# A change to a kernel

A Trainium2 kernel in raw Bass. Each change is traced through the code before it is run; then its result is given, and at the end why.

## The inputs

The reference program's inputs, by name, type and shape:

~~~text
L0_attn_x: float32 [4, 512, 256]
L0_attn_Wx: float32 [512, 256]
L0_attn_Wz: float32 [512, 256]
L0_attn_WB: float32 [8192, 256]
L0_attn_WC: float32 [8192, 256]
L0_attn_Wdt: float32 [64, 256]
L0_attn_Wlam: float32 [64, 256]
L0_attn_Wth: float32 [4096, 256]
L0_attn_A_log: float32 [64]
L0_attn_Bn_w: float32 [128]
L0_attn_Cn_w: float32 [128]
L0_attn_B_bias: float32 [64, 128]
L0_attn_C_bias: float32 [64, 128]
L0_attn_Wout: float32 [256, 512]
L0_ffn_Wr: float32 [64, 256]
L0_ffn_Wg: float32 [64, 256, 96]
L0_ffn_Wu: float32 [64, 256, 96]
L0_ffn_Wd: float32 [64, 96, 256]
~~~

## The kernel

This version passes the check below. Parts that the changes do not touch are left out, as marked.

~~~python
from contextlib import ExitStack, nullcontext
import numpy as np
import concourse.bass as bass
from concourse import mybir
F32 = mybir.dt.float32
F32R = mybir.dt.float32r
I32, U32 = mybir.dt.int32, mybir.dt.uint32
ALU = mybir.AluOpType
ACT = mybir.ActivationFunctionType
AX_X = mybir.AxisListType.X
P = 128
BATCH, SEQ, D = 4, 512, 256
SG = 2
KD = D // P
NE, NI, TOPK = 64, 96, 8
TT = SEQ // P
RT = SG * TT
# ... lines 18 to 23 stand in the diff
NH, HP, NS = 64, 8, 128
NP = NH // 2
CL = 64
NC = SEQ // CL
DIN = NH * HP
KI = DIN // P
UN = 4
PW = 2 * HP
ROWW = 2 * SEQ + 32 * NC
BCW, THW = 4 * KD * P, KD * P
ATW = BCW + THW
EPS_LN, EPS_NORM = 1e-5, 1e-6
MAGIC = 12582912.0
TWO_PI = 6.283185
class Signal:
    def __init__(self, every, ctx, nc, name, ahead=0, unit=1):
        self.sem, self.first, self.unit = ctx.enter_context(nc.semaphore(name)), 1 + ahead, unit
        every.append(self)
    def at(self, n):
        return n * self.unit + self.first
# ... lines 44 to 51 left out
def build(nc, x_in, w_gu, w_down, w_router, w_att, w_x, w_z, w_dtl, w_dth, a_log, w_out, bias_in, norm_w_in,
          rank_in, ident_in, cst_in, out):
    with ExitStack() as ctx:
        signals = []
        def ev(name, ahead=0):
            return Signal(signals, ctx, nc, name, ahead)
        def arr(name):
            return Signal(signals, ctx, nc, name, unit=16)
        def soft(name):
            return Signal(signals, ctx, nc, name, ahead=-1, unit=16)
# ... lines 62 to 64 left out
        sb = sb_in(ctx)
# ... lines 66 to 68 left out
        xc, sq = sb("xc", [P, KD, SEQ]), sb("sq", [P, KD, SEQ])
        std, rstd = sb("std", [P, TT]), sb("rstd", [P, TT])
        eps_ln, eps_nm, magic, half_pi = (sb(n, [P, 1]) for n in ("eps_ln", "eps_nm", "magic", "half_pi"))
        mean_w = sb("mean_w", [P, P])
        ident = sb("ident", [P, P])
        wr_sb = sb("wr_sb", [P, KD, NE])
        CST = {}
        at_col = 0
        for n, w in (("shift_mask", SEQ), ("diag_mask", CL), ("last_row", 1), ("head_mask", 4),
                     ("chunk_mask", 2), ("one_hot", P + 6)):
            CST[n] = (at_col, w)
            at_col += w
        cst = sb("cst", [P, at_col])
        constant = lambda n: cst[:, CST[n][0]:CST[n][0] + CST[n][1]]
        one_hot = constant("one_hot")
        before, every = sb("before", [P, P], F32R), sb("every", [P, P], F32R)
        col = sb("col", [P, 2])
# ... lines 86 to 92 stand in the diff
        ic = [sb(f"ic{i}", [P, 1], U32) for i in range(2)]
        with ExitStack() as ffn_ctx:
            sb = sb_in(ffn_ctx)
            wgu = sb("wgu", [P, NE, KD, NI2])
            std1, rstd1 = sb("std1", [P, TT]), sb("rstd1", [P, TT])
            lmax, wsum, wrec = sb("lmax", [P, RT]), sb("wsum", [P, RT]), sb("wrec", [P, RT])
            top, slot8 = sb("top", [P, RT, TOPK]), sb("slot8", [P, RT, TOPK])
# ... lines 100 to 108 stand in the diff
            slot, nth, fourth = (sb(n, [P, RT * TOPK]) for n in ("slot", "nth", "fourth"))
            wd = [sb(f"wd{i}", [NI, D]) for i in range(NWD)]
            xgT = [sb(f"xgT{i}", [P, KD, P]) for i in range(2)]
            sg, hh = ([sb(f"{n}{i}", [P, NI]) for i in range(2)] for n in ("sg", "hh"))
            hT = [sb(f"hT{i}", [NI, P]) for i in range(2)]
            ys = [sb(f"ys{i}", [P, 4, D]) for i in range(NYS)]
            acc = [sb(f"acc{i}", [P, D]) for i in range(2)]
            with ExitStack() as route_ctx:
                sb = sb_in(route_ctx)
                xn1, xc1, sq1 = (sb(n, [P, KD, SEQ]) for n in ("xn1", "xc1", "sq1"))
# ... lines 119 to 124 stand in the diff
        sb = sb_in(attn_ctx)
        xbc = [sb(f"xbc{i}", [P, 4, SEQ]) for i in range(4)]
        rot = [sb(f"rot{i}", [P, 4, SEQ]) for i in range(2)]
        tmp = sb("tmp", [P, 4, SEQ])
        cs_sn = [sb(f"cs_sn{i}", [P, 2, SEQ]) for i in range(2)]
        ths, nfr = (sb(n, [P, SEQ]) for n in ("ths", "nfr"))
        sqt = sb("sqt", [P, 2, SEQ])
        sqs = sb("sqs", [P, 2, SEQ])
        btr = sb("btr", [P, 2, SEQ])
        x1 = sb("x1", [P, NH, TT, HP])
        rho = sb("rho", [P, NH, TT])
        x1p = [sb(f"x1p{i}", [P, P]) for i in range(4)]
        xwp = [sb(f"xwp{i}", [P, P]) for i in range(2)]
        st_in = bank[7][:, 256:512]
        st = sb("st", [P, 32 * NC])
        ysb = sb("ysb", [P, TT, DIN])
        decay_t = sb("decay_t", [P, NC, NP, 2])
# ... lines 142 to 145 left out
        wb_raw, th_raw = keep[:, 0:4, :].rearrange("p t d -> p (t d)"), sb("th_raw", [P, D])
        acc4, ykq = keep[:, 4:8, :], sb("ykq", [P, D])
# ... lines 148 to 158 left out
        dks = [xc[:, i, :] for i in range(2)]
        m1, own = sq[:, 0, :], sq[:, 1, :]
        cinv = sq[:, 0, 0:TT * NH].rearrange("p (t n) -> p t n", t=TT)
# ... lines 162 to 165 left out
        dth = rot[0][0:NH, 0, :]
        alpha = rot[0][0:NH, 1, :]
        alpha0 = rot[0][0:NH, 2, :]
        dect = rot[0][0:NH, 3, :]
        hrow = rot[1][0:NH, 0:3, :].rearrange("p a b -> p (a b)")[:, 0:ROWW]
        dtk = tmp[:, 0, :].rearrange("p (s t n) -> p s t n", s=2, t=TT)
        lamk = tmp[:, 1, :].rearrange("p (s t n) -> p s t n", s=2, t=TT)
        gam = tmp[:, 2, 0:TT * NH].rearrange("p (t n) -> p t n", t=TT)
        oml = tmp[:, 2, TT * NH:].rearrange("p (t n) -> p t n", t=TT)
        dlt = tmp[:, 3, 0:TT * NH].rearrange("p (t n) -> p t n", t=TT)
        coef = tmp[:, 3, TT * NH:].rearrange("p (t n) -> p t n", t=TT)
        silu_z = [sqt[:, 0, :], sqt[:, 1, :], sqs[:, 0, :], sqs[:, 1, :]]
        gated = rot[1]
        row_dram = nc.dram_tensor("row_dram", [NP, 2, ROWW], F32, kind="Internal").ap()
        rr_dram = [nc.dram_tensor(f"rr_dram{i}", [8, SEQ], F32, kind="Internal").ap() for i in range(2)]
        a_const, a_x = arr("a_const"), arr("a_x")
        a_wgu, a_out = arr("a_wgu"), arr("a_out")
# ... lines 183 to 189 stand in the diff
        e_lg, e_sub, e_ex, e_chain, e_mask, e_rank, e_tc, e_row = (
            ev(n) for n in "e_lg e_sub e_ex e_chain e_mask e_rank e_tc e_row".split())
        e_idx, e_owner, e_w8, e_xtT, e_xt = (ev(n) for n in "e_idx e_owner e_w8 e_xtT e_xt".split())
        e_xgT, e_xe, e_gu, e_sl, e_hh, e_hTm, e_hT, e_dn, e_ys = (
            ev(n) for n in "e_xgT e_xe e_gu e_sl e_hh e_hTm e_hT e_dn e_ys".split())
        e_cm, e_aT = ev("e_cm"), ev("e_aT")
        e_xo = ev("e_xo")
        def end_phase(e, n):
            e.drain().then_inc(e_phase.sem, 1)
            e.wait_ge(e_phase.sem, e_phase.at(5 * (n + 1)))
            e.nop(nofuse=True)
        def stream(s):
            if isinstance(s, int):
                return lambda k: xs[:, s, k, :]
            return lambda k: xs[:, bass.ds(s, 1), k, :].rearrange("p a t -> p (a t)")
        e_rb = ev("e_rb")
        LN_TILES = [(xc, sq, xn, xh, xl, std, rstd, bank[2], bank[3]),
                    (xc1, sq1, xn1, None, None, std1, rstd1, bank[4], bank[5])]
        def layernorm_pe(e, r, streams):
            runs = [(r + i, x) + LN_TILES[i] for i, x in enumerate(streams)]
            for r, x, xc, sq, xn, h, l, std, rstd, mb, vb in runs:
# ... lines 211 to 213 left out
            for r, x, xc, sq, xn, h, l, std, rstd, mb, vb in runs:
                e.wait_ge(e_sq.sem, e_sq.at(r + 1))
                for t in range(TT):
                    for k in range(KD):
                        ins = e.matmul(vb[:, t:t + 1], sq[:, k, t * P:(t + 1) * P], mean_w[:, 0:1], start=k == 0, stop=k == KD - 1)
                ins.then_inc(e_var.sem, 1)
            for r, x, xc, sq, xn, h, l, std, rstd, mb, vb in runs:
# ... lines 221 to 224 left out
        def layernorm_dve(e, r, streams, b=None):
            runs = [(r + i, x) + LN_TILES[i] for i, x in enumerate(streams)]
            for r, x, xc, sq, xn, h, l, std, rstd, mb, vb in runs:
                e.wait_ge(e_mean.sem, e_mean.at(r + 1))
                for k in range(KD):
                    ins = e.tensor_tensor(xc[:, k, :], x(k), mb[:, :], ALU.subtract)
                ins.then_inc(e_xc.sem, 1)
            for r, x, xc, sq, xn, h, l, std, rstd, mb, vb in runs:
                e.wait_ge(e_std.sem, e_std.at(r + 1))
                e.reciprocal(rstd[:, :], std[:, :]).then_inc(e_rstd.sem, 1)
            for r, x, xc, sq, xn, h, l, std, rstd, mb, vb in runs:
                e.wait_ge(e_rb.sem, e_rb.at(r + 1))
                for k in range(KD):
                    e.tensor_tensor(xn[:, k, 0:SEQ], xc[:, k, :], mb[:, :], ALU.mult).then_inc(e_xn.sem, 1)
            for r, x, xc, sq, xn, h, l, std, rstd, mb, vb in runs if b is not None else ():
                for k in range(KD):
                    e.wait_ge(e_xh.sem, e_xh.at(KD * b + k + 1))
                    e.tensor_tensor(l[:, k, :], xn[:, k, 0:SEQ], h[:, k, :].bitcast(F32), ALU.subtract).then_inc(e_xl.sem, 1)
        def layernorm_act(e, r, streams, b=None):
            runs = [(r + i, x) + LN_TILES[i] for i, x in enumerate(streams)]
            for r, x, xc, sq, xn, h, l, std, rstd, mb, vb in runs:
                e.wait_ge(e_xc.sem, e_xc.at(r + 1))
                e.activation(sq[:, :, :], xc[:, :, :], ACT.Square).then_inc(e_sq.sem, 1)
            for r, x, xc, sq, xn, h, l, std, rstd, mb, vb in runs:
                e.wait_ge(e_var.sem, e_var.at(r + 1))
                e.activation(std[:, :], vb[:, 0:TT], ACT.Sqrt, bias=eps_ln[:, 0:1]).then_inc(e_std.sem, 1)
            for r, x, xc, sq, xn, h, l, std, rstd, mb, vb in runs if b is not None else ():
# ... lines 252 to 258 stand in the diff
        xTb, gub, hTb, dnb, aTb = bank[0:2], bank[2:4], bank[4], bank[5:7], bank[7]
        half_streams = lambda h: [stream(h * SG + s) for s in range(SG)]
        per_half = lambda a, h, n: a[:, h * n:h * n + n] if isinstance(h, int) else a[:, bass.ds(h * n, n)]
        def route_pe(e, g, h, r):
            e.wait_ge(e_xt.sem, e_xt.at(4 * g))
            e.wait_ge(e_owner.sem, e_owner.at(g))
            layernorm_pe(e, r, half_streams(h))
            for s in range(SG):
                x = (xn, xn1)[s]
                e.wait_ge(e_xn.sem, e_xn.at(KD * (r + s + 1)))
                for t in range(TT):
                    for k in range(KD):
                        ins = e.matmul(lgb[:, (s * TT + t) * NE:(s * TT + t + 1) * NE], x[:, k, t * P:(t + 1) * P], wr_sb[:, k, :],
                                       start=k == 0, stop=k == KD - 1)
                ins.then_inc(e_lg.sem, 1)
            for p in range(4):
                x = (xn, xn1)[p // 2]
# ... lines 276 to 278 left out
                        ins = e.transpose(xtb[p][:, (t * KD + k) * P:(t * KD + k + 1) * P], x[:, k, c * P:(c + 1) * P], ident[:, :])
                ins.then_inc(e_xtT.sem, 1)
            e.wait_ge(e_mask.sem, e_mask.at(g + 1))
            e.matmul(rkb[:, :], before[:, :], chosen[:, :, :].rearrange("p t n -> p (t n)"), start=True, stop=False, skip_group_check=True)
            for t in range(RT - 1):
                n = RT - 1 - t
                e.matmul(rkb[:, (t + 1) * NE:].rearrange("p (t n) -> p t n", n=NE), every[:, :],
                         chosen[:, t, :].unsqueeze(1).to_broadcast([P, n, NE]), start=False, stop=t == RT - 2, skip_group_check=True)
            for t in range(RT):
                ins = e.matmul(cntb, every[:, :], chosen[:, t, :], start=t == 0, stop=t == RT - 1)
            ins.then_inc(e_rank.sem, 1)
            e.wait_ge(e_tc.sem, e_tc.at(g + 1))
            e.transpose(rowb, ecol[:, 0:1], ident[:, :]).then_inc(e_row.sem, 1)
        def route_act(e, g, h, r):
            layernorm_act(e, r, half_streams(h))
            e.wait_ge(e_sub.sem, e_sub.at(g + 1))
            e.activation(ex[:, :, :], lg[:, :, :], ACT.Exp).then_inc(e_ex.sem, 1)
# ... lines 296 to 302 stand in the diff
        def match_dve(e, g, h, i):
            k = i // 3
            if i % 3 == 0:
                slots = slot8[:, :, k:k + 1].to_broadcast([P, RT, NE])
                ins = e.tensor_tensor(ex[:, :, :], lg[:, :, :], slots, ALU.is_equal)
            elif i % 3 == 1:
                ins = e.scalar_tensor_tensor(ex[:, :, :], ex[:, :, :], 0.5, comb[:, :, :], ALU.mult, ALU.mult)
            else:
                ins = e.tensor_reduce(per_half(w8, h, RT)[:, :, k], ex[:, :, :], AX_X, ALU.add)
            ins.then_inc(e_mt.sem, 1)
            e.wait_ge(e_mt.sem, e_mt.at(g * 3 * TOPK + i + 1))
        def route_dve(e, g, h, r):
            n = [0]
            def step(ins, alone=False):
                ins.then_inc(e_chain.sem, 1)
                n[0] += 1
                e.wait_ge(e_chain.sem, e_chain.at(g * CHAIN + n[0]))
                if alone:
                    e.nop(nofuse=True)
            layernorm_dve(e, r, half_streams(h))
            logits = lgb[:, 0:RT * NE].rearrange("p (t n) -> p t n", t=RT)
            wide = lambda a: a[:, :].unsqueeze(2).to_broadcast([P, RT, NE])
            per_expert = lambda a: a[:, :].unsqueeze(1).to_broadcast([P, RT, NE])
            e.wait_ge(e_lg.sem, e_lg.at(SG * (g + 1)))
            step(e.tensor_reduce(lmax[:, :], logits, AX_X, ALU.max))
            e.tensor_tensor(lg[:, :, :], logits, wide(lmax), ALU.subtract).then_inc(e_sub.sem, 1)
            e.wait_ge(e_ex.sem, e_ex.at(g + 1))
            e.nop(nofuse=True)
            for t in range(RT):
                ins = e.max(top[:, t, :], ex[:, t, :])
            step(ins, True)
            for t in range(RT):
                ins = e.match_replace(rest[:, t, :], top[:, t, :], ex[:, t, :], -1.0)
            step(ins)
            e.tensor_scalar(chosen[:, :, :], rest[:, :, :], 0.0, None, ALU.is_lt).then_inc(e_mask.sem, 1)
            step(e.scalar_tensor_tensor(comb[:, :, :], rest[:, :, :], 0.0, ex[:, :, :], ALU.is_lt, ALU.mult))
            step(e.tensor_reduce(wsum[:, :], comb[:, :, :], AX_X, ALU.add))
            step(e.reciprocal(wrec[:, :], wsum[:, :]))
            step(e.tensor_tensor(comb[:, :, :], comb[:, :, :], wide(wrec), ALU.mult))
# ... lines 342 to 348 stand in the diff
                step(e.scalar_tensor_tensor(nblk[:, :], cntb, -float(P), rest0[:, :], ALU.add, ALU.add))
                step(e.tensor_scalar(nblk[:, :], nblk[:, :], 0.0, None, ALU.max))
                step(e.tensor_scalar(nblk[:, :], nblk[:, :], 1.0 / P, 0.5 - 1.0 / (2 * P), ALU.mult, ALU.add))
            step(e.tensor_scalar(nblk[:, :], nblk[:, :], MAGIC, None, ALU.add))
            step(e.tensor_scalar(nblk[:, :], nblk[:, :], -MAGIC, None, ALU.add))
            step(e.tensor_tensor_scan(cumb[:, :], col[:, 1:2].to_broadcast([P, NE]), nblk[:, :], 0.0, ALU.mult, ALU.add))
            if h == 0:
                step(e.scalar_tensor_tensor(rest0[:, :], nblk[:, :], -float(P), cntb, ALU.mult, ALU.add))
                step(e.tensor_scalar(limit[:, :], nblk[:, :], float(P), None, ALU.mult))
                step(e.tensor_scalar(full0[:, :], cumb[:, NE - 1:NE], 1.0, None, ALU.mult))
                step(e.tensor_tensor(base[:, :], cumb[:, :], nblk[:, :], ALU.subtract))
# ... lines 360 to 367 stand in the diff
                step(e.tensor_tensor(delta[:, :], cumb[:, :], nblk[:, :], ALU.subtract))
                step(e.scalar_tensor_tensor(base[:, :], part_of[:, :], float(P), rest0[:, :], ALU.mult, ALU.add))
                step(e.scalar_tensor_tensor(delta[:, :], delta[:, :], -1.0, part_of[:, :], ALU.add, ALU.subtract))
                step(e.tensor_scalar(base[:, :], base[:, :], 1.0, None, ALU.add))
                step(e.tensor_scalar(delta[:, :], delta[:, :], float(P), None, ALU.mult))
            ranks = rkb[:, :].rearrange("p (t n) -> p t n", t=RT)
            step(e.tensor_tensor(ex[:, :, :], ranks, per_expert(limit), ALU.is_ge))
            step(e.tensor_tensor(ex[:, :, :], ex[:, :, :], per_expert(delta), ALU.mult))
            step(e.tensor_tensor(lg[:, :, :], ranks, per_expert(base), ALU.add))
            step(e.tensor_tensor(lg[:, :, :], lg[:, :, :], ex[:, :, :], ALU.add))
            step(e.tensor_tensor(lg[:, :, :], lg[:, :, :], chosen[:, :, :].bitcast(F32), ALU.mult), True)
            for t in range(RT):
# ... lines 380 to 390 stand in the diff
                step(e.tensor_scalar(part[:, :], part[:, :], -MAGIC, None, ALU.add))
# ... lines 392 to 397 stand in the diff
                e.scalar_tensor_tensor(own0[:, :], ecol[:, :], float(NE), ecol[:, :], ALU.is_lt, ALU.mult).then_inc(e_tc.sem, 1)
            else:
                e.tensor_tensor(ecol[:, :], ecol[:, :], own0[:, :], ALU.max).then_inc(e_tc.sem, 1)
            for i in range(3 * TOPK if h == 0 else 0):
                match_dve(e, g, h, i)
                if i == 2:
                    owner_dve(e, g, h)
            if h == 1:
                owner_dve(e, g, h)
            e.nop(nofuse=True).then_inc(e_w8.sem, 1)
            assert n[0] <= CHAIN
            for _ in range(CHAIN - n[0]):
                e.sem_inc(e_chain.sem, 1)
        GI = {0: 0, 2: 1, 3: 2}
        def scattered(e, h, c):
            if h == 1:
                e.wait_ge(a_sc.sem, a_sc.at(RT * TOPK * (c + 1)))
            for i in range(2 if h == 0 else 0):
                e.wait_ge(a_sp[i].sem, a_sp[i].at(RT * TOPK // 2 * (c + 1)))
        def scatter_pool(e, g, t):
            h = g % NH2
            if t == 0:
                e.wait_ge(e_idx.sem, e_idx.at(g + 1))
                e.wait_ge(e_xt.sem, e_xt.at(4 * (g + 1)))
                e.wait_ge(a_zf[h].sem, a_zf[h].at(8 - 4 * h))
            for k in range(TOPK):
                c = (h * RT + t) * TOPK + k
                e.indirect_dma_start(xd[0:NRB * P, :] if h == 0 else xd, bass.IndirectOffsetOnAxis(idx[:, c:c + 1], 0), xt[h][:, t, :], None).then_inc((a_sp[k % 2] if h == 0 else a_sc).sem, 16)
# ... lines 426 to 449 stand in the diff
            e.wait_ge(e_xo.sem, e_xo.at(u))
            for m in range(KD):
                ins = e.transpose(aTb[:, m * P:(m + 1) * P], acc[u % 2][:, m * P:(m + 1) * P], ident[:, :])
            ins.then_inc(e_aT.sem, 1)
        def token_dve(e, g, t):
# ... lines 455 to 462 stand in the diff
            def owners(n):
                if part(n) is not None:
                    return [part(n) + i for i in range(4)]
                e.load(pe_regs, owner[0:1, listed(n):listed(n) + 4])
                return [e.snap(v, min_val=0, max_val=NE - 1) for v in pe_regs]
            def x_in_feature_rows(n):
                f = (B + n) // 4
                if n % 4 == 0:
                    e.wait_ge(a_xg[f % NXG].sem, a_xg[f % NXG].at(f // NXG + 1))
                if B + n >= 2:
                    e.wait_ge(e_xe.sem, e_xe.at(B + n - 1))
                for k in range(KD):
                    ins = e.transpose(xTb[n % 2][:, k * P:(k + 1) * P], xg[f % NXG][:, n % 4, k * P:(k + 1) * P], ident[:, :])
                ins.then_inc(e_xgT.sem, 1)
            def gate_up(n, v):
                e.wait_ge(e_xe.sem, e_xe.at(B + n + 1))
                if B + n >= 2:
                    e.wait_ge(e_hh.sem, e_hh.at(B + n - 1))
                for k in range(KD):
                    w = wgu[:, v, k, :] if isinstance(v, int) else wgu[:, bass.ds(v, 1), k, :].rearrange("p a c -> p (a c)")
                    ins = e.matmul(gub[n % 2][:, 0:NI2], xgT[n % 2][:, k, :], w, start=k == 0, stop=k == KD - 1)
                ins.then_inc(e_gu.sem, 1)
            def h_in_rows(n):
                e.wait_ge(e_hh.sem, e_hh.at(B + n + 1))
                e.wait_ge(e_hT.sem, e_hT.at(B + n))
                e.transpose(hTb[0:NI, 0:P], hh[n % 2][:, :], ident[:, :]).then_inc(e_hTm.sem, 1)
            def down(n):
                e.wait_ge(e_hT.sem, e_hT.at(B + n + 1))
                e.wait_ge(a_wd[n % NWD].sem, a_wd[n % NWD].at((B + n) // NWD + 1))
                if B + n >= 2:
                    e.wait_ge(e_ys.sem, e_ys.at(B + n - 1))
                e.matmul(dnb[n % 2][:, 0:D], hT[n % 2][:, :], wd[n % NWD][:, :], start=True, stop=True).then_inc(e_dn.sem, 1)
# ... lines 495 to 500 left out
            for n in range(LB + 2):
                if n + 1 < LB:
                    x_in_feature_rows(n + 1)
                if n < LB:
                    gate_up(n, v[n % 4])
                if 0 <= n - 1 < LB:
# ... lines 507 to 509 left out
                if n % 4 == 3 and n + 1 < LB:
# ... lines 511 to 516 left out
        def blocks_act(e, c):
            B = c * LB
            def feature_rows(n):
                e.wait_ge(e_xgT.sem, e_xgT.at(B + n + 1))
                if B + n >= 2:
                    e.wait_ge(e_gu.sem, e_gu.at(B + n - 1))
                e.activation(xgT[n % 2][:, :, :].rearrange("p k c -> p (k c)"), xTb[n % 2][:, 0:D], ACT.Copy).then_inc(e_xe.sem, 1)
            def gate(n):
                e.wait_ge(e_gu.sem, e_gu.at(B + n + 1))
                if B + n >= 2:
                    e.wait_ge(e_hh.sem, e_hh.at(B + n - 1))
                e.activation(sg[n % 2][:, :], gub[n % 2][:, 0:NI], ACT.Silu).then_inc(e_sl.sem, 1)
            def y_out(n):
                e.wait_ge(e_dn.sem, e_dn.at(B + n + 1))
                f = (B + n) // 4
                if n % 4 == 0:
                    e.wait_ge(a_ys[f % NYS].sem, a_ys[f % NYS].at(f // NYS))
                e.activation(ys[f % NYS][:, n % 4, :], dnb[n % 2][:, 0:D], ACT.Copy).then_inc(e_ys.sem, 1)
            feature_rows(0)
            for n in range(LB + 2):
                if n + 1 < LB:
                    feature_rows(n + 1)
                if n < LB:
# ... lines 540 to 542 left out
        def blocks_dve(e, c):
            B = c * LB
            def hidden(n):
                e.wait_ge(e_sl.sem, e_sl.at(B + n + 1))
                if B + n >= 2:
                    e.wait_ge(e_hTm.sem, e_hTm.at(B + n - 1))
                e.tensor_tensor(hh[n % 2][:, :], sg[n % 2][:, :], gub[n % 2][:, NI:NI2], ALU.mult).then_inc(e_hh.sem, 1)
            def hidden_rows(n):
                e.wait_ge(e_hTm.sem, e_hTm.at(B + n + 1))
                if B + n >= 2:
                    e.wait_ge(e_dn.sem, e_dn.at(B + n - 1))
                e.tensor_copy(hT[n % 2][:, :], hTb[0:NI, 0:P]).then_inc(e_hT.sem, 1)
            for n in range(LB + 2):
                if n < LB:
                    hidden(n)
                if 0 <= n - 1 < LB:
                    hidden_rows(n - 1)
                if 4 <= n < 4 + 3 * TOPK:
                    match_dve(e, NH2 * c + 1, 1, n - 4)
                i = n - NRB - LATE
                if 0 <= i and n < LB:
                    combine_dve(e, NH2 * c, i // TOPK, i % TOPK)
# ... lines 565 to 575 stand in the diff
            def owners(n):
                if part(n) is not None:
                    return [part(n) + i for i in range(4)]
                e.load(sp_regs[0:4], owner[0:1, listed(n):listed(n) + 4])
                return [e.snap(v, min_val=0, max_val=NE - 1) for v in sp_regs[0:4]]
            def load_x(q):
# ... lines 582 to 591 stand in the diff
                e.dma_start(xg[r % NXG][:, :, :].rearrange("p b d -> p (b d)"), by_four(xd, q)).then_inc(a_xg[r % NXG].sem, 16)
            def load_down(n, v):
                if B + n >= NWD:
                    e.wait_ge(e_dn.sem, e_dn.at(B + n - NWD + 1))
                e.dma_start(wd[n % NWD][:, :], w_down[v] if isinstance(v, int) else w_down[bass.ds(v, 1), :, :].rearrange("a i d -> (a i) d")).then_inc(a_wd[n % NWD].sem, 16)
            def store_y(q):
# ... lines 598 to 603 stand in the diff
            load_down(0, v[0])
            load_down(1, v[1])
            if c == 0:
                e.wait_ge(e_w8.sem, e_w8.at(NH2))
            load_x(0)
            load_x(1)
            for n in range(LB + 4):
                if n + 2 < LB:
                    if n % 4 == 2:
                        v = owners(n + 2)
# ... lines 614 to 621 stand in the diff
            blocks_pe(e, c)
            for t in range(RT if c else 0):
                token_pe(e, NH2 * c + 1, t)
        def ffn_act(e, c, r):
            for h in range(c, NH2):
                route_act(e, h + NH2 * c, h, h * SG + r)
            blocks_act(e, c)
        def ffn_dve(e, c, r):
            for h in range(c, NH2):
                route_dve(e, h + NH2 * c, h, h * SG + r)
            blocks_dve(e, c)
            for t in range(RT if c else 0):
                for k in range(TOPK):
                    combine_dve(e, NH2 * c + 1, t, k)
                token_dve(e, NH2 * c + 1, t)
        def ffn_pool(e, c):
            for t in range(RT if c == 0 else 0):
                scatter_pool(e, NH2 * c, t)
            e.sem_inc(e_sct.sem, 1)
# ... lines 641 to 643 left out
            e.sem_inc(e_sct.sem, 1)
# ... lines 645 to 648 left out
            if c == 0:
                for i in range(NYS):
                    e.wait_ge(a_ys[i].sem, a_ys[i].at((LB // 4 - i + NYS - 1) // NYS))
        def ffn_sp(e, c):
            for i in range(4):
                n = slice(i * NE // 4, (i + 1) * NE // 4)
# ... lines 655 to 658 left out
        e_gc, e_ic, e_az, e_tk, e_xst = (ev(n) for n in "e_gc e_ic e_az e_tk e_xst".split())
        a_gk = soft("a_gk")
        gathers = lambda b: isinstance(b, int)
        def index_pool(e, n, q, j, first):
            c = bass.ds(first + q, 1) if not isinstance(first + q, int) else slice(first + q, first + q + 1)
            e.tensor_copy(ic[j % 2][:, :], idx[:, c]).then_inc(e_ic.sem, 1)
            e.wait_ge(e_ic.sem, e_ic.at(n + 1))
            e.nop(nofuse=True)
        def gather_turn_pool(e, b, n, q, j):
            e.wait_ge(e_gc.sem, e_gc.at(n))
            e.nop(nofuse=True)
            index_pool(e, n, q, j, RT * TOPK + b * NP)
            e.indirect_dma_start(ykq[:, :], None, yd, bass.IndirectOffsetOnAxis(ic[j % 2][:, 0:1], 0)).then_inc(a_gk.sem, 16)
        def gather_turn_dve(e, b, n, q, it, j):
            tile = bass.ds(it >> 1, 1) if not isinstance(it, int) else slice(it >> 1, (it >> 1) + 1)
            w = w8[:, :, :].rearrange("p t k -> p (t k)")
            c = RT * TOPK + b * NP + q
            w = w[:, c:c + 1] if isinstance(c, int) else w[:, bass.ds(c, 1)]
            acc = acc4[:, tile, :].rearrange("p a d -> p (a d)")
# ... lines 678 to 680 left out
            e.scalar_tensor_tensor(acc, ykq[:, :], w, acc, ALU.mult, ALU.add).then_inc(e_gc.sem, 1)
# ... lines 682 to 693 left out
        def stage_act(e, b, n, q, it, j):
            tile = (b - SG) * TT + (it >> 1)
            e.wait_ge(a_sp[j % 2].sem, a_sp[j % 2].at(RT * TOPK // 2 + (b - SG) * (NP // 2) + it * 2 + j // 2))
            e.nop(nofuse=True)
            e.activation(stage[j % 2][:, :], keep[:, bass.ds(tile, 1), :].rearrange("p a d -> p (a d)"), ACT.Copy).then_inc(e_xst.sem, 1)
        def scatter_turn_pool(e, b, n, q, it, j):
            e.wait_ge(a_sp[j % 2].sem, a_sp[j % 2].at(RT * TOPK // 2 + (b - SG) * (NP // 2) + it * 2 + j // 2))
# ... lines 701 to 704 left out
            e.indirect_dma_start(xd[0:NRB * P, :], bass.IndirectOffsetOnAxis(ic[j % 2][:, 0:1], 0), stage[j % 2][:, :], None).then_inc(a_sp[j % 2].sem, 16)
        def zero_fill_sp(e, h, w):
            n = NE // 4
            for first in ((0, NE) if h == 0 else (NRB,)):
                rows = xd[first * P:(first + NE) * P, :].rearrange("(p b) d -> p (b d)", p=P)
                for i in range(4):
                    src = xg[2][:, 0:w, :].rearrange("p a d -> p (a d)").unsqueeze(1).to_broadcast([P, n // w, w * D])
                    e.dma_start(rows[:, i * n * D:(i + 1) * n * D].rearrange("p (b d) -> p b d", d=w * D), src).then_inc(a_zf[h].sem, 16)
# ... lines 713 to 719 left out
        e_wbh, e_wbs, e_thh, e_ths = (ev(n) for n in "e_wbh e_wbs e_thh e_ths".split())
        is_first = lambda b: isinstance(b, int) and b == 0
        pair_of = lambda a, q: a[q] if isinstance(q, int) else a[bass.ds(q, 1)].rearrange(
            "a p w -> (a p) w" if len(a.shape) == 3 else "a p h w -> (a p) h w")
        e_th, e_tu, e_cum = ev("e_th", 1), ev("e_tu"), ev("e_cum")
        e_rnd, e_nfr, e_afr, e_cs = ev("e_rnd"), ev("e_nfr"), ev("e_afr"), ev("e_cs")
        e_xb, e_xcc = ev("e_xb"), ev("e_xcc", 2)
        e_t, e_R, e_D, e_xw, e_xp = ev("e_t", 6), ev("e_R"), ev("e_D"), ev("e_xw"), ev("e_xp")
        e_G, e_M, e_bte, e_bt = ev("e_G"), ev("e_M", 1), ev("e_bte"), ev("e_bt", 4)
        e_S, e_sm, e_H, e_Y, e_yev = ev("e_S", 1), ev("e_sm"), ev("e_H", 2), ev("e_Y", 3), ev("e_yev")
        e_pj, e_X, e_sqs, e_ssm, e_sr = ev("e_pj", 4), ev("e_X", 2), ev("e_sqs", 2), ev("e_ssm", 2), ev("e_sr")
        e_rl, e_p1, e_p2, e_p3, e_p4, e_p5, e_pc = (ev(n) for n in "e_rl e_p1 e_p2 e_p3 e_p4 e_p5 e_pc".split())
        e_z, e_sz, e_yT, e_gt, e_o = (ev(n) for n in "e_z e_sz e_yT e_gt e_o".split())
# ... lines 733 to 810 left out
        e_pd, e_pu, e_p6 = ev("e_pd"), ev("e_pu"), ev("e_p6")
# ... lines 812 to 816 left out
        def prep_dve(e, b):
            n = [0]
            def step(ins):
                ins.then_inc(e_pd.sem, 1)
                n[0] += 1
                e.wait_ge(e_pd.sem, e_pd.at(b * PREP_STEPS + n[0]))
# ... lines 823 to 828 left out
            for part in (hm, tm):
                ins = e.tensor_scalar(part(sp_u), part(sp_e), 1.0, None, ALU.add)
            ins.then_inc(e_pu.sem, 1)
            e.wait_ge(e_pu.sem, e_pu.at(b + 1))
            for part in (hm, tm):
                ins = e.scalar_tensor_tensor(part(sp_e), part(sp_u), 1.0, part(sp_e), ALU.subtract, ALU.subtract)
# ... lines 835 to 837 left out
            for part in (hm, tm):
                ins = e.tensor_tensor(part(sp_l), part(sp_l), part(sp_e), ALU.subtract)
# ... lines 840 to 849 left out
            step(e.tensor_tensor(alpha, alpha, alpha0, ALU.subtract))
# ... lines 851 to 879 left out
        e_x12, e_z0 = ev("e_x12"), ev("e_z0")
# ... lines 881 to 911 left out
        def wb_low_dve(e, q, j):
            e.wait_ge(e_wbh.sem, e_wbh.at(q + 1))
            e.tensor_tensor(wb[j % 2][:, 1, :], wb_raw[:, :], wb[j % 2][:, 0, :].bitcast(F32), ALU.subtract).then_inc(e_wbs.sem, 1)
# ... lines 915 to 923 left out
        def th_low_dve(e, q, j):
            e.wait_ge(e_thh.sem, e_thh.at(q + 1))
            e.tensor_tensor(th[j % 2][:, 1, :], th_raw[:, :], th[j % 2][:, 0, :].bitcast(F32), ALU.subtract).then_inc(e_ths.sem, 1)
# ... lines 927 to 971 left out
        def row_sp(e, dst, q, cols, sem):
            for a in range(2):
                src = row_dram[q] if isinstance(q, int) else row_dram[bass.ds(q, 1)].rearrange("a r w -> (a r) w")
# ... lines 975 to 990 left out
        def T_dve1(e, m, j, cnt):
            e.wait_ge(e_th.sem, e_th.at(m + 1))
            e.wait_ge(a_dt[j % 2].sem, a_dt[j % 2].at(2 * cnt))
            e.scalar_tensor_tensor(W[2][:, :], W[2][:, :], float(1 / (2 * np.pi)), dt_bc[j % 2][:, :], ALU.mult, ALU.mult).then_inc(e_tu.sem, 1)
# ... lines 995 to 997 left out
        def T_dve2(e, m, j):
# ... lines 999 to 1001 left out
            e.scalar_tensor_tensor(nfr[:, :], W[2][:, :], MAGIC, cum[:, :], ALU.subtract, ALU.subtract).then_inc(e_nfr.sem, 1)
# ... lines 1003 to 1057 left out
        e_rc = ev("e_rc")
# ... lines 1059 to 1100 left out
        def F_dve3(e, n, j, q, types):
# ... lines 1102 to 1107 left out
            for ty in types:
                bias_of = lambda i: bias[:, bass.ds(q, 1) if not isinstance(q, int) else slice(q, q + 1), i:i + 1].rearrange("p a c -> p (a c)")
# ... lines 1110 to 1113 left out
        def F_pool(e, n, j, types):
            R = rot[j % 2]
            for ty in types:
                e.wait_ge(e_t.sem, e_t.at(2 * n + ty + 1))
                e.tensor_tensor(R[:, 2 * ty, :], R[:, 2 * ty, :], tmp[:, 2 * ty + 1, :], ALU.subtract)
# ... lines 1119 to 1121 left out
        e_own, e_Dp = ev("e_own"), ev("e_Dp")
        def own_pool(e, n, q):
            blocks = lambda a: a.rearrange("p (c w) -> p c w", w=CL)
            r = rho[:, bass.ds(2 * q, 2) if not isinstance(q, int) else slice(2 * q, 2 * q + 2), :].rearrange("p a t -> p (a t)")
# ... lines 1126 to 1132 left out
        def XP_act(e, n, j, q):
            e.wait_ge(e_Y.sem, e_Y.at(n - 3))
            for dst, src in ((x1p, x1),):
                v = src[:, bass.ds(2 * q, 2) if not isinstance(q, int) else slice(2 * q, 2 * q + 2), :, :]
# ... lines 1137 to 1215 left out
        def Y_dve(e, p, q4, n, nfr_done):
# ... lines 1217 to 1219 left out
            else:
                dec, cols = decay_t[CL:P, :, bass.ds(q4, UN), :], bass.ds(q4 * PW, UN * PW)
# ... lines 1222 to 1229 left out
        e_ym = ev("e_ym")
# ... lines 1231 to 1506 left out
        def start_signals(e, n):
            for v in signals[n::5]:
                if v.first:
                    e.sem_inc(v.sem, v.first)
# ... lines 1511 to 1554 left out
        def _(e):
            start_signals(e, 2)
            e.memset(mean_w[:, :], 1.0 / D)
            e.memset(xn[:, :, SEQ:], 0.0)
            e.memset(eps_nm[:, :], EPS_NORM)
            e.memset(magic[:, :], MAGIC)
            e.memset(half_pi[:, :], float(np.pi / 2))
# ... lines 1562 to 1624 left out
def arrays_of(a):
# ... lines 1626 to 1629 left out
    def tiles(w, eo):
        w = w.reshape(NP, 2, -1, eo, D).transpose(0, 3, 4, 1, 2).reshape(NP, eo, KD, P, P)
# ... lines 1632 to 1647 left out
    arrays = {
        "x_in": x,
        "w_gu": gate_up.reshape(NE, KD, P, NI2).transpose(2, 0, 1, 3),
# ... lines 1651 to 1666 left out
def kernel(**inputs):
# ... lines 1668 to 1676 left out
    return np.ascontiguousarray(got.transpose(0, 3, 2, 1).reshape(BATCH, SEQ, D))
~~~

## The check

Each version is built for the chip and then run in the instruction-level simulator with its race detector on. The run must end, and the outputs must be finite and agree with the reference within bounds. A version can fail by a data race, a semaphore race, a deadlock, NaN or inf, wrong values, a read of memory that it has not written, or a refusal by the build. The simulator fills memory that was never written with NaN and refuses most reads of bytes that still belong to an earlier tile.

## Change 1, to the kernel above

~~~diff
--- before.py
+++ after.py
@@ -18,6 +18,8 @@
 NH2 = BATCH // SG
 NRB = 2 * NE
 LB = NRB + NE
+HEAD = NE // 2
+RING = 5
 NXG, NWD, NYS = 3, 4, 3
 NI2 = 2 * NI
 SLOTS = LB * P
@@ -86,7 +88,7 @@
         idx = sb("idx", [P, NH2 * RT * TOPK], U32)
         w8 = sb("w8", [P, NH2 * RT, TOPK])
         owner = sb("owner", [1, NRB], I32)
-        need = sb("need", [1, NE // 4], I32)
+        need = sb("need", [1, NE // 4 + NH2], I32)
         rest0 = sb("rest0", [P, NE])
         full0, own0 = sb("full0", [P, 1]), sb("own0", [P, 1])
         keep = sb("keep", [P, RT, D])
@@ -100,9 +102,9 @@
             nblk, cumb, base, past, delta, limit, part_of = (
                 sb(n, [P, NE]) for n in ("nblk", "cumb", "base", "past", "delta", "limit", "part_of"))
             needf = sb("needf", [1, NE // 4])
+            last_group = sb("last_group", [1, 1])
             ecol = sb("ecol", [P, 1])
             xt = [keep, sb("xt1", [P, RT, D])]
-            yk = keep
             rank_raw = xt[1][:, :, :].rearrange("p t d -> p (t d)")[:, 0:2 * P + 2]
             xg = [xh[:, :, :].bitcast(F32).rearrange("p k (b d) -> p (k b) d", d=D), xl[:, :, :].bitcast(F32).rearrange("p k (b d) -> p (k b) d", d=D),
                   sb("xg2", [P, 4, D])]
@@ -119,6 +121,10 @@
                 lg, ex, rest = (sb(n, [P, RT, NE]) for n in ("lg", "ex", "rest"))
                 comb = rest
                 chosen = sb("chosen", [P, RT, NE], F32R)
+            rows_of = lambda a: [a[:, i, j * D:(j + 1) * D] for i in range(KD) for j in range(SEQ // D)]
+            flat = lambda a: a[:, :, :].rearrange("p t n -> p (t n)")
+            yk = [[a[:, k, :] for k in range(TOPK)] for a in xt] + [
+                rows_of(xc) + rows_of(sq), rows_of(xc1) + rows_of(sq1), rows_of(xn1) + [flat(a)[:, i * D:(i + 1) * D] for a in (lg, ex) for i in range(2)]]
         xd, yd = (nc.dram_tensor(n, [SLOTS, D], F32, kind="Internal").ap() for n in ("xd", "yd"))
         watt_dram = nc.dram_tensor("watt_dram", [NP, P, 2, ATW], F32R, kind="Internal").ap().bitcast(F32)
         attn_ctx = ctx
@@ -183,7 +189,7 @@
         a_zf, a_sc = [arr(f"a_zf{i}") for i in range(NH2)], soft("a_sc")
         a_sp = [soft(f"a_sp{i}") for i in range(2)]
         a_xg, a_wd, a_ys = ([arr(f"{n}{i}") for i in range(c)] for n, c in (("a_xg", NXG), ("a_wd", NWD), ("a_ys", NYS)))
-        a_yk = [soft(f"a_yk{i}") for i in range(TOPK)]
+        a_yk = [soft(f"a_yk{i}") for i in range(2 * RING)]
         e_init, e_phase = ev("e_init"), ev("e_phase")
         e_mean, e_xc, e_sq, e_var, e_std, e_rstd, e_xn, e_xh, e_xl = (
             ev(n) for n in "e_mean e_xc e_sq e_var e_std e_rstd e_xn e_xh e_xl".split())
@@ -252,7 +258,7 @@
                 for k in range(KD):
                     e.wait_ge(e_xn.sem, e_xn.at(KD * r + k + 1))
                     e.activation(h[:, k, :], xn[:, k, 0:SEQ], ACT.Copy).then_inc(e_xh.sem, 1)
-        CHAIN = 46
+        CHAIN = 50
         pe_regs, sp_regs = [], []
         lgb, rkb, cntb, rowb = bank[0], bank[1], bank[0][:, 0:NE], bank[0][0:1, P:2 * P]
         xtb = [bank[6], bank[7], bank[2], bank[3]]
@@ -296,7 +302,7 @@
             for p in range(4):
                 e.wait_ge(e_xtT.sem, e_xtT.at(4 * g + p + 1))
                 e.activation(xt[h][:, 2 * p:2 * p + 2, :].rearrange("p t d -> p (t d)"), xtb[p][:, :], ACT.Copy).then_inc(e_xt.sem, 1)
-        e_mt, e_sct = ev("e_mt"), ev("e_sct")
+        e_mt, e_sct, e_land = ev("e_mt"), ev("e_sct"), ev("e_land")
         def owner_dve(e, g, h):
             e.wait_ge(e_row.sem, e_row.at(g + 1))
             e.tensor_scalar(owner[:, :], rowb, float(NE - 1), None, ALU.min).then_inc(e_owner.sem, 1)
@@ -342,7 +348,7 @@
             e.wait_ge(e_rank.sem, e_rank.at(g + 1))
             e.wait_ge(e_mask.sem, e_mask.at(g + 1))
             step(e.tensor_tensor_scan(part_of[:, :], col[:, 1:2].to_broadcast([P, NE]), col[:, 1:2].to_broadcast([P, NE]),
-                                      float((NRB if h else NE) - 1), ALU.mult, ALU.add))
+                                      float(NRB - 1), ALU.mult, ALU.add))
             if h == 0:
                 step(e.tensor_scalar(nblk[:, :], cntb, 1.0 / P, -0.5 + 1.0 / (2 * P), ALU.mult, ALU.add))
             else:
@@ -360,8 +366,8 @@
                 step(e.tensor_tensor(delta[:, :], part_of[:, :], cumb[:, :], ALU.subtract))
                 step(e.tensor_scalar(base[:, :], base[:, :], float(P), 1.0, ALU.mult, ALU.add))
                 step(e.tensor_scalar(delta[:, :], delta[:, :], float(P), None, ALU.mult))
-                step(e.tensor_scalar(needf[:, :], part_of[0:1, 3:NE:4], full0[0:1, 0:1], float(NE - 1), ALU.subtract, ALU.is_gt))
-                e.tensor_scalar(need[:, :], needf[:, :], 1.0, float(e_sct.at(2 * (g // NH2) + 1)), ALU.mult, ALU.add)
+                step(e.tensor_scalar(needf[:, :], part_of[0:1, 3:NE:4], full0[0:1, 0:1], float(NRB - 1), ALU.subtract, ALU.is_gt))
+                e.tensor_scalar(need[:, 0:NE // 4], needf[:, :], 1.0, float(e_sct.at(2 * (g // NH2) + 1)), ALU.mult, ALU.add)
             else:
                 step(e.tensor_scalar(limit[:, :], rest0[:, :], -1.0, float(P), ALU.mult, ALU.add))
                 step(e.tensor_scalar(cumb[:, :], cumb[:, :], full0[:, 0:1], None, ALU.add))
@@ -380,11 +386,10 @@
                 ins = e.max(slot8[:, t, :], lg[:, t, :])
             step(ins)
             step(e.tensor_scalar(slot[:, :], slot8[:, :, :].rearrange("p t k -> p (t k)"), -1.0, None, ALU.add))
-            if h == 1:
-                step(e.tensor_scalar(nth[:, :], slot[:, :], float(NE * P), float(NE * P), ALU.is_ge, ALU.mult))
-                step(e.tensor_scalar(fourth[:, :], slot[:, :], float(NRB * P), -float(NRB * P), ALU.is_ge, ALU.mult))
-                step(e.tensor_tensor(slot[:, :], slot[:, :], nth[:, :], ALU.add))
-                step(e.tensor_tensor(slot[:, :], slot[:, :], fourth[:, :], ALU.add))
+            step(e.tensor_scalar(nth[:, :], slot[:, :], float(HEAD * P), float(NE * P), ALU.is_ge, ALU.mult))
+            step(e.tensor_scalar(fourth[:, :], slot[:, :], float(NRB * P), -float((NRB + NE - HEAD) * P), ALU.is_ge, ALU.mult))
+            step(e.tensor_tensor(slot[:, :], slot[:, :], nth[:, :], ALU.add))
+            step(e.tensor_tensor(slot[:, :], slot[:, :], fourth[:, :], ALU.add))
             for part, rows in ((nth, P), (fourth, 4 * P)):
                 step(e.tensor_scalar(part[:, :], slot[:, :], 1.0 / rows, -0.5 + 0.5 / rows, ALU.mult, ALU.add))
                 step(e.tensor_scalar(part[:, :], part[:, :], MAGIC, None, ALU.add))
@@ -392,6 +397,11 @@
             step(e.tensor_scalar(fourth[:, :], fourth[:, :], 4.0 * P - 4.0, None, ALU.mult))
             step(e.scalar_tensor_tensor(fourth[:, :], nth[:, :], 1.0 - 4.0 * P, fourth[:, :], ALU.mult, ALU.add))
             e.scalar_tensor_tensor(per_half(idx, h, RT * TOPK), slot[:, :], 4.0, fourth[:, :], ALU.mult, ALU.add).then_inc(e_idx.sem, 1)
+            step(e.tensor_scalar(last_group[:, :], cumb[0:1, NE - 1:NE], -float(HEAD), 0.0, ALU.add, ALU.max))
+            step(e.tensor_scalar(last_group[:, :], last_group[:, :], 0.25, 0.5 - 0.125, ALU.mult, ALU.add))
+            step(e.tensor_scalar(last_group[:, :], last_group[:, :], MAGIC, None, ALU.add))
+            e.tensor_scalar(need[:, NE // 4 + h:NE // 4 + h + 1], last_group[:, :], -MAGIC,
+                            float(e_land.at(LB // 4 * (g // NH2) + (HEAD + NE) // 4)), ALU.add, ALU.add)
             step(e.tensor_scalar(past[:, :], cumb[:, :], col[:, 0:1], None, ALU.is_le))
             step(e.tensor_reduce(ecol[:, :], past[:, :], AX_X, ALU.add))
             if h == 0:
@@ -426,24 +436,33 @@
         def gather_pool(e, g, t):
             h, v = g % NH2, GI[g]
             if t == 0:
-                for i in range(NYS):
-                    e.wait_ge(a_ys[i].sem, a_ys[i].at((LB // 4 * (g // NH2) + (NRB if h == 0 else LB) // 4 - i + NYS - 1) // NYS))
+                if g == 0:
+                    e.wait_ge(e_land.sem, e_land.at(NRB // 4))
+                else:
+                    e.wait_ge(e_land.sem, e.value_load(need[0:1, NE // 4 + h:NE // 4 + h + 1], min_val=e_land.at((LB + HEAD + NE) // 4),
+                                                       max_val=e_land.at(2 * LB // 4)))
+                    e.nop(nofuse=True)
                 scattered(e, 0, g // NH2)
+                e.wait_ge(e_mt.sem, e_mt.at((g // NH2 + 1) * NH2 * 3 * TOPK))
+            u = v * RT + t
+            if u >= RING:
+                e.wait_ge(e_cm.sem, e_cm.at((u - RING + 1) * TOPK))
             for k in range(TOPK):
                 c = (h * RT + t) * TOPK + k
-                e.wait_ge(e_cm.sem, e_cm.at((v * RT + t - 1) * TOPK + k + 1 if v + t else 0))
-                e.indirect_dma_start(yk[:, k, :], None, yd[0:NRB * P, :] if h == 0 else yd, bass.IndirectOffsetOnAxis(idx[:, c:c + 1], 0)).then_inc(a_yk[k].sem, 16)
+                e.indirect_dma_start(yk[u % RING][k], None, yd[0:NRB * P, :] if h == 0 else yd, bass.IndirectOffsetOnAxis(idx[:, c:c + 1], 0)).then_inc(a_yk[u % RING * 2 + k * 2 // TOPK].sem, 16)
         def combine_dve(e, g, t, k):
             h, u = g % NH2, GI[g] * RT + t
             w = w8[:, h * RT + t, k:k + 1]
-            e.wait_ge(a_yk[k].sem, a_yk[k].at(u + 1))
+            if k % (TOPK // 2) == 0:
+                s = a_yk[u % RING * 2 + k * 2 // TOPK]
+                e.wait_ge(s.sem, s.at((u // RING + 1) * (TOPK // 2)))
             if k == 0:
                 if u >= 2:
                     e.wait_ge(e_aT.sem, e_aT.at(u - 1))
-                e.tensor_scalar(acc[u % 2][:, :], yk[:, k, :], w, None, ALU.mult).then_inc(e_cm.sem, 1)
+                e.tensor_scalar(acc[u % 2][:, :], yk[u % RING][k], w, None, ALU.mult).then_inc(e_cm.sem, 1)
             else:
                 e.wait_ge(e_cm.sem, e_cm.at(u * TOPK + k))
-                e.scalar_tensor_tensor(acc[u % 2][:, :], yk[:, k, :], w, acc[u % 2][:, :], ALU.mult, ALU.add).then_inc(e_cm.sem, 1)
+                e.scalar_tensor_tensor(acc[u % 2][:, :], yk[u % RING][k], w, acc[u % 2][:, :], ALU.mult, ALU.add).then_inc(e_cm.sem, 1)
         def token_pe(e, g, t):
             u = GI[g] * RT + t
             e.wait_ge(e_cm.sem, e_cm.at((u + 1) * TOPK))
@@ -455,8 +474,8 @@
             u, s, c = GI[g] * RT + t, (g % NH2) * SG + t // TT, slice(t % TT * P, t % TT * P + P)
             e.wait_ge(e_aT.sem, e_aT.at(u + 1))
             e.tensor_tensor(xs[:, s, :, c], xs[:, s, :, c], aTb[:, 0:D].rearrange("p (m c) -> p m c", m=KD), ALU.add).then_inc(e_xo.sem, 1)
-        part = lambda n: n - NE if NE <= n < NRB else None
-        listed = lambda n: n if n < NE else n - NE
+        part = lambda n: n - HEAD if HEAD <= n < HEAD + NE else None
+        listed = lambda n: n if n < HEAD else n - NE
         tile_end = lambda t: NRB + LATE + TOPK * (t + 1)
         def blocks_pe(e, c):
             B = c * LB
@@ -565,11 +584,11 @@
                 for t in range(RT - 2):
                     if n == tile_end(t) + 5:
                         token_dve(e, NH2 * c, t)
-            token_dve(e, NH2 * c, RT - 2)
             for i in range(LB - NRB - LATE, RT * TOPK):
                 combine_dve(e, NH2 * c, i // TOPK, i % TOPK)
-            token_dve(e, NH2 * c, RT - 1)
-        LATE = 8
+                if i % TOPK == TOPK - 1:
+                    token_dve(e, NH2 * c, i // TOPK)
+        LATE = 10
         by_four = lambda a, m: a[4 * P * m:4 * P * (m + 1), :].rearrange("(p b) d -> p (b d)", b=4)
         def blocks_sp(e, c):
             B = c * LB
@@ -582,10 +601,10 @@
                 r = B // 4 + q
                 if q == 0:
                     scattered(e, 0, c)
-                if q < NE // 4:
+                if q < HEAD // 4:
                     e.wait_ge(e_sct.sem, e.value_load(need[0:1, q:q + 1], min_val=e_sct.at(2 * c + 1), max_val=e_sct.at(2 * c + 2)))
                     e.nop(nofuse=True)
-                if q == NE // 4:
+                if q == HEAD // 4:
                     e.wait_ge(e_sct.sem, e_sct.at(2 * c + 2))
                 if r >= NXG:
                     e.wait_ge(e_xgT.sem, e_xgT.at(4 * (r - NXG + 1)))
@@ -598,6 +617,10 @@
                 r = B // 4 + q
                 e.wait_ge(e_ys.sem, e_ys.at(4 * (r + 1)))
                 e.dma_start(by_four(yd, q), ys[r % NYS][:, :, :].rearrange("p b d -> p (b d)")).then_inc(a_ys[r % NYS].sem, 16)
+            def landed(q):
+                r = B // 4 + q
+                e.wait_ge(a_ys[r % NYS].sem, a_ys[r % NYS].at(r // NYS + 1))
+                e.sem_inc(e_land.sem, 1)
             e.wait_ge(a_zf[1].sem, a_zf[1].at(4))
             e.wait_ge(e_owner.sem, e_owner.at(NH2 * (c + 1)))
             v = owners(0)
@@ -614,8 +637,12 @@
                     load_down(n + 2, v[(n + 2) % 4])
                 if n % 4 == 2 and n >= 6:
                     store_y(n // 4 - 1)
+                if n % 4 == 1 and n >= 13:
+                    landed(n // 4 - 3)
                 if n % 4 == 0 and n + 8 < LB:
                     load_x(n // 4 + 2)
+            for q in range(LB // 4 - 2, LB // 4):
+                landed(q)
         def ffn_pe(e, c, r):
             for h in range(c, NH2):
                 route_pe(e, h + NH2 * c, h, h * SG + r)
~~~

### Trace

1. The diff, hunk by hunk.
 - `HEAD = 32`, `RING = 5`.
 - `need` grows to [1, 18].
 - `last_group` [1, 1] is new; `yk = keep` goes.
 - `yk` becomes five lists of eight [P, 256] views over `xt[0]`, `xt[1]`, `xc`/`sq`, `xc1`/`sq1`, and `xn1`/`lg`/`ex`.
 - `a_yk` goes from 8 to 10 semaphores, and `CHAIN` from 46 to 50.
 - `e_land` is new.
 - `part_of` always starts from `NRB - 1`; `needf` is rebased.
 - The slot remap runs for both halves with new thresholds; three `last_group` steps and a `need` write are added.
 - `gather_pool` and `combine_dve` use the ring.
 - `part`/`listed` use HEAD.
 - The DVE tail changes, and `LATE` becomes 10.
 - `load_x` thresholds use HEAD.
 - `landed` is added on SP, in the loop and after it.

2. View shapes. `rows_of(xc)` gives KD * SEQ//D = 4 rows and `sq` gives 4 more: 8. `xn1` gives 4. `flat(lg)` is 8*64 = 512 wide, so 2 views, and `ex` gives 2 more: 8. Every list has TOPK entries and stays inside its tensor. The growth is 8 bytes in `need` plus one small tile.

3. Is the block layout consistent? `part_of[j]` is 127 + (j+1) = 128 + j. Logical slots of 128 blocks and more get +64 and -(128+64-32) = -160, so partial block j lands at 32 + j. Logical 32..127 gets +64 and lands at 96..191. Logical 0..31 stays. `part(n)` covers 32..95 and `listed(n)` gives n or n-64, the exact inverse. Half 0 has at most 8192/128 = 64 full blocks, so logical 63 becomes 127, inside `xd[0:NRB*P]` and `yd[0:NRB*P]`. Both masks read `slot` before either add. HEAD is a multiple of 4, so the four-row interleave does not straddle a boundary.

4. Does `needf` still mark the right groups? It tests 128 + j - full0 > 127, that is j >= full0, for the last block j of each group. Only q < 8 is read, where physical equals logical. At q == 8 the wait is for `e_sct.at(2 * c + 2)`, which covers the shared partial blocks. Correct.

5. `CHAIN`. Half 1: 7 steps to the normalised `comb`, scan 8, three `nblk` steps 11, two MAGIC 13, `cumb` 14, seven in the else branch 21, five to masked `lg` 26, `slot8` 27, `slot` 28, four remap 32, six rounding 38, two `fourth` 40, three `last_group` 43, `past`/`ecol` 45. Half 0 reaches 44. Both are below 50, and the rest is padded by `e.sem_inc`.

6. `last_group`: max(F-32, 0)*0.25 + 0.375, rounded. F-32 = 0 gives 0, 1 gives 1, 4 gives 1, 5 gives 2: a ceiling. The target is `e_land.at(48c + 24 + that)`, since blocks 96 onward begin at group 24. For c = 1 the bounds at(72) and at(96) match `min_val` and `max_val`. In half 1, `cumb` already has `full0` added, so it counts both halves.

7. Can Pool load `need` before DVE writes it? The write carries no increment and follows the `e_idx` increment. For g=2, Pool has passed `e_idx.at(4)` in the g=3 scatter, and DVE reaches that after all of route g=2. For g=3, the `e_mt.at(96)` wait made at g=2, t=0 follows route g=3. ScalarE and VectorE queues are strict FIFO according to the Trainium skill's PSUM page, and later chained steps separate the write from those increments. Closed.

8. `e_land` counts. `landed` runs at n = 13, 17, ..., 193 for q = 0..45, then 46 and 47: 48 per round. `store_y(q)` is issued at n = 4q+6, earlier than landed(q) at 4q+13. The target `a_ys[r % 3].at(r // 3 + 1)` is full completion of that one store, because `y_out` does not refill the buffer before the earlier store is done. The DMA page of the Trainium skill says that only the full 16 means the data has landed, and that is what is awaited.

9. Deadlock? Gather g=0 needs at(32), so landed(31), at SP n=137. DVE first stalls on a combine at n = 128+10 = 138, after `hidden_rows(137)`. SP by n=137 needs `e_dn` for block 135 and `e_ys` through block 131, both reachable by then. g=2 has a maximum of 24+8 = 32 groups, the same distance. Gather u=5 waits for `e_cm.at(8)`, tile 0 combined, which needs only gather u=0. No cycle.

10. Who still uses the ring memory when a gather writes it? `keep`: `scattered(e, 0, c)` waits for the half-0 scatters. `xt[1]` is the half-1 scatter source, and `scattered(e, 0, ...)` does not cover `a_sc`. However, `e_land` at 32 groups passed through SP's wait for `e_sct.at(2 * c + 2)` at q == 8. That signal must already mean landed half-1 scatters, because SP's loads of the shared blocks rely on it; the Pool lines before it are left out.

11. `xc`, `sq`, `xc1`, `sq1`: the PE variance reads reach DVE through `e_var`, `e_std`. `xn1`: the transposes reach ACT through `e_xtT` and Pool through `e_xt.at(4 * (g + 1))`. `lg`/`ex`: `match_dve` for half 1 runs inside the blocks at n = 4..27, so this is the real hazard. The added `e_mt.at((c + 1) * 48)` covers it, with 24 increments per g. `rest`/`comb` is not in the ring.

12. Ring semaphores. Tile u uses `a_yk[u%5*2]` and the next one, four DMAs each. DVE waits at k=0 and k=4 for 16*4*(u//5+1), the total of all issued on it. u=5 is issued only after tile 0's eight `e_cm`, so increments of two rounds do not mix. At c=1, u=8 waits for `e_cm.at(32)`, consistent with the running u.

13. DVE tail. The loop covers i = 0..53 (n up to 191), and the tail starts at 192-138 = 54. Tile 6 ends at 55, then `token_dve(6)`; tile 7 ends at 63, then `token_dve(7)`. `tile_end(5)+5` = 191 is inside the loop. The PE token calls are left out; any that follow `tile_end` shift with it.

14. Could a g=2 or g=3 gather race with later stores into `yd`? Its rows stop at the groups counted in step 6, while later groups may still be storing. The kernel's `load_x` already reads `xd` groups beside an in-flight half-1 scatter of other rows, so disjoint rows are the intended ordering. The dynamic bound is exact.

15. Weighing. No certain fault was found. The riskiest access is the gather into `lg`/`ex` and `xt[1]`, closed by the `e_mt` wait and by `e_land` through `e_sct`. What remains open lies in the left-out Pool and PE token lines. The forecast is that the version passes.

Verdict before the run: it passes the check (chance of passing: 77 in 100).

### Result

The version passed the check. It also gave the right result on a Trainium2 chip.

## Why change 1 passed

A near version deadlocked:

~~~text
DeadlockException: Deadlock detected!
simulate(): machine quiescent with 8 timeline(s) still parked — deadlock:
  Core 0: PE waits for DVE, DVE waits for PE.
  The program has branches, so an instruction said to be still to come may never run.
  Core 0: PE is stuck at I-4841 (EventSemaphore, just before kernel.py:471): e_cm (Sem162) is 55 and must be >= 57. DVE I-25077 (TensorScalarPtr, kernel.py:465) would add 1, but comes 1 instruction after I-25075, where DVE is stuck; 137 more instructions would add to it.
[cut]
~~~

From that version to this one:

~~~diff
--- before.py
+++ after.py
@@ -585,8 +585,8 @@
                     if n == tile_end(t) + 5:
                         token_dve(e, NH2 * c, t)
-            token_dve(e, NH2 * c, RT - 2)
             for i in range(LB - NRB - LATE, RT * TOPK):
                 combine_dve(e, NH2 * c, i // TOPK, i % TOPK)
-            token_dve(e, NH2 * c, RT - 1)
+                if i % TOPK == TOPK - 1:
+                    token_dve(e, NH2 * c, i // TOPK)
         LATE = 10
         by_four = lambda a, m: a[4 * P * m:4 * P * (m + 1), :].rearrange("(p b) d -> p (b d)", b=4)
~~~

The place that could most easily have broken is the DVE tail, because `LATE` goes from 8 to 10. Inside the block loop `i = n - NRB - LATE` now ends at 191 - 138 = 53, so the tail loop starts at 192 - 128 - 10 = 54. Tile 6 owns i = 48 to 55, so its last two combines fall in the tail. With `LATE = 8` the tail started at 56, and tile 6 was complete before it.

The version puts `if i % TOPK == TOPK - 1:` and `token_dve(e, NH2 * c, i // TOPK)` inside the tail loop, so each token step follows its eighth combine.

The near version called `token_dve(e, NH2 * c, RT - 2)` first. DVE there likely waited on `e_aT.at(7)`, while PE in `token_pe` for u = 6 waits for `e_cm.at(56)`, which is 57. Only 54 combines had run, and `e_cm` stood at 55, as the message prints. The missing combines stand behind DVE's own wait: I-25077 comes one instruction after I-25075, where DVE is stuck.

The rule comes from the code and the message: an engine must issue the increments that its partner needs before it waits for that partner.

The trace in hindsight. The forecast was right. Step 13 decided it: its 54, 55 and 63 recount, and it places `token_dve(6)` after tile 6's last combine. It did not set this against PE's `e_cm.at(56)` wait, and step 15 ranked another access as riskiest, so the cycle that nearly occurred was never spelled out.

Step 10 inferred, from SP's reliance on it and without the left-out Pool lines, that `e_sct` means landed half-1 scatters; step 13 left the PE token calls open; step 14 leaned on intended ordering. The pass settles these for the simulator's run: the race detector found nothing and the wait structure ended. The chip run gave the right result, which shows the values there but proves no ordering.

To carry over. When a change shifts how far a software-pipelined loop gets before its tail, recompute which items are left over, and check for each of the tail's waits on the partner engine that every item the partner waits for before it gives that signal is issued before the wait.
